# A change to a kernel

A Trainium2 kernel in raw Bass. Each change is traced through the code before it is run; then its result is given, and at the end why.

## The inputs

The reference program's inputs, by name, type and shape:

~~~text
x: float32 [8, 256, 512]
ctx_2048: float32 [8, 256, 512]
g_xattn: float32 [2]
g_ffn: float32 [2]
L0_xattn_w: float32 [512]
L0_xattn_u: float32 [512]
L0_ffn_W1: float32 [2048, 512]
L0_ffn_W2: float32 [512, 2048]
L0_ffn_W3: float32 [2048, 512]
L1_xattn_time_decay: float32 [512]
L1_xattn_time_first: float32 [512]
L1_ffn_gate_w: float32 [8, 512]
L1_ffn_w1: float32 [8, 1024, 512]
L1_ffn_w2: float32 [8, 512, 1024]
L1_ffn_w3: float32 [8, 1024, 512]
~~~

## The kernel

This version passes the check below. Parts that the changes do not touch are left out, as marked.

~~~python
from contextlib import ExitStack
import concourse.bass as bass
from concourse import mybir
F32 = mybir.dt.float32
F16 = mybir.dt.float16
I32 = mybir.dt.int32
ALU = mybir.AluOpType
ACT = mybir.ActivationFunctionType
AX = mybir.AxisListType.X
P = 128
BATCH, T, D = 8, 256, 512
TOK = BATCH * T
NT = 512
NG = TOK // NT
NB = NT // T
C = D // P
W = C * NT
H = 2048
J = H // P
E, I = 8, 1024
IC = I // P
TILES = NT // P
EPS = 1e-5
JITTER2 = 0.02
SW = 256.0
SX = 64.0
SH = 16.0
U_TOP = 80.0
SLOTS = 2 * TOK // P + E - 1
SPARE = (SLOTS - 2 * TOK // P) * P
AHEAD = 8
TURNS = 4
COLS = SLOTS + AHEAD
LIST = E * TOK + SPARE + AHEAD * P
EXPERT = 2 * C * I + IC * D
U = NT
EU = EXPERT // U
NU = E * EU
RING = 4
QUEUES = 2
ADD, SUB, MUL, MAXO = ALU.add, ALU.subtract, ALU.mult, ALU.max
UNITS = [[1, 1, 1, 2, 2, 2, 3, 1, 1, 1, 4, 5, 5, 5, 5, 5],
         [4, 4, 3, 1, 1, 2, 3, 3, 3, 4, 3, 1, 1, 2, 3, 4],
         [4, 4, 3, 1, 1, 2, 3, 3, 3, 4, 3, 1, 1, 2, 3, 4],
         [4, 4, 4, 4, 3, 3, 3, 4, 4, 4, 4, 5, 5, 5, 4, 4]]
assert sum(map(sum, UNITS)) == NU
STEPS = [("stats", 0, 0), ("r0", 0, 1), ("newton", 1, 0), ("norm", 1, 1), ("kT0", 2, 0), ("kT1", 2, 1), ("scan", 3, 0),
         ("den", 4, 0), ("ln", 4, 1), ("mix", 5, 0), ("yT0", 6, 0), ("yT1", 6, 1), ("tail", 7, 0), ("r2", 7, 1),
         ("newton2", 8, 0), ("norm2", 8, 1), ("xT0", 9, 0), ("xT1", 9, 1), ("last", 10, 0)]
BRANCHES = [("pre", 0), ("pre", 1), ("pre", 2), ("post", 0), ("pre", 3), ("post", 1), ("post", 2), ("post", 3)]
FIRST = {("pre", 1): 0, ("pre", 2): 16, ("post", 0): 24, ("pre", 3): 32, ("post", 1): 40, ("post", 2): 49}
GATES = {0: (39, 41, 43), 1: (53, 55, 57), 2: (60, 61, 62)}
PROLOGUE = ["stats", "r0", ("b", 3), ("q", 0), "newton", "norm", ("q", 3), "kT0", "kT1", ("q", 1), ("w", 0), "scan",
            ("w", 1), ("q", 2), "den", "ln", ("h", 0), "mix", ("h", 1), "yT0", "yT1", ("h", 2), "tail", "r2", ("h", 3),
            "newton2", "norm2", "xT0", "xT1", "last"]
QORDER = [u for k, u in (x for x in PROLOGUE if isinstance(x, tuple)) if k == "q"]
LATE = {0: 2, 1: 3, 2: 4, 7: 5, 8: 6, 9: 7}
EPILOGUE = [("post", NG - 1, s) for s, _, _ in STEPS] + [("post", NG - 1, s) for s in ("gate1", "gate2", "rank")]
def branch_index(kind, g):
    return BRANCHES.index((kind, g))
def posts_before(b):
    return sum(kind == "post" for kind, _ in BRANCHES[:b])
def steps_beside(g, j, place):
    n, found = J * g + j, []
    for kind, gb in BRANCHES:
        if (kind, gb) in FIRST:
            found += [(kind, gb, s) for s, d, at in STEPS if FIRST[kind, gb] + d == n and at == place]
        if kind == "post" and gb in GATES and place == 0:
            found += [(kind, gb, s) for s, at in zip(("gate1", "gate2", "rank"), GATES[gb]) if at == n]
    return found
def chunk_units(g, j):
    first = sum(map(sum, UNITS[:g])) + sum(UNITS[g][:j])
    return list(range(first, first + UNITS[g][j]))
def bank_fills():
    def of(kind, step):
        return step in ("kT0", "kT1", "yT0", "yT1", "xT0", "xT1", "rank") or (kind == "post" and step == "last")
    order = [("pre", 0, s) for s in PROLOGUE if isinstance(s, str)]
    for g in range(NG):
        for j in range(J):
            order += steps_beside(g, j, 0) + steps_beside(g, j, 1)
    return [x for x in order + EPILOGUE if of(x[0], x[2])]
FILLS = bank_fills()
def build(nc, x_tm, ctx_cm, vecs, gains, w13, w2t, gate_t, ew, had, ident,
          tri, ones16, tok_id, ebase, desc, blocks, slot_no, spare_rows, zero_rows, out):
    ctx = ExitStack()
    with ctx:
        def sb(name, shape, dt):
            return ctx.enter_context(nc.sbuf_tensor(name, shape, dt))
        def sem(name):
            return ctx.enter_context(nc.semaphore(name))
        xn_rows = nc.dram_tensor("xn_rows", (TOK + P, D), F32).ap()
        e16 = nc.dram_tensor("e16", (NU * P, 2 * U), F16).ap()
        row_list = nc.dram_tensor("row_list", (LIST, 2), I32).ap()
# ... lines 94 to 96 left out
        X = sb("X", [P, NG, TILES, D], F32)
        V = sb("V", [P, W], F32)
        A1 = sb("A1", [P, W], F32)
        E1 = sb("E1", [P, W], F32)
        SQ = sb("SQ", [P, W], F32)
        xs = sb("xs", [P, 2, 2, C, NT], F16)
        sg = sb("sg", [P, NT], F32)
        raw = sb("raw", [P, RING, U], F32)
# ... lines 105 to 109 left out
        eu = sb("eu", [P, 2, C], F32)
# ... lines 111 to 119 left out
        entry = sb("entry", [P, 2, TOK // P, 2], I32)
# ... lines 121 to 140 left out
        PS = ctx.enter_context(nc.psum_tensor("PS", [P, 8, NT], F32))
        bank = lambda n: PS[:, n, :]
        ABANK, BBANK, OUT0, S0, S1 = 0, 1, 2, 6, 7
        HBANKS = [2, 3, 4, 5, 0, 1]
        side = PS[:, S0:S0 + 2, :].rearrange("p b n -> p (b n)")
        names = """const_in hot_in idn_in gains_th dec_ready eu_ready zeroed
            w_hi w_lo q_bf q_bf3 q_hi q_lo had_out had_hi had_lo spare_in
            v_in stats_done r0_done newton_done norm_done side_full e1_done scan_done den_done ln_done rec_done
            y_done y2_done add_done xh_done xl_done kt_done raw_done
            a_done b_done sig_done s_done hid_done hh_done hl_done down_done resid_done
# ... lines 151 to 156 left out
        q_in = [sem(f"q_in{n}") for n in range(4)]
# ... lines 158 to 170 left out
        later = lambda t, c: seq(t, c)[:, :, 1:T]
        before = lambda t, c: seq(t, c)[:, :, 0:T - 1]
        half = lambda t, a: t[:, :].rearrange("p (c a t) -> p c a t", c=C, t=T)[:, :, a, :]
        flat = lambda t: t.rearrange("p r n -> p (r n)")
        xs_as = lambda h: xs[:, h, :, :, :].rearrange("p a c n -> p (a c n)").bitcast(F32)
        wstage = [xs_as(0), xg(1)] + [xg(2 + u % 2) for u in range(2, 2 * C)]
        qstage = [xg(1), xg(2), xg(3), flat(raw[:, :, :])]
        qtmp = [xs_as(1), SQ[:, :]]
        NW, NQ = 2 * C, 4
        def w_dst(u, h):
            return wj[:, 4 * (u // 2):4 * (u // 2) + 4, u % 2, h, :]
        def q_dst(u, h):
            return wj[:, bass.ds(u, 4, 4), 2, h, :]
        four = lambda t: t.rearrange("p (j d) -> p j d", d=D)
        blockv = ctx.enter_context(nc.Block())
        CONSTS = [(hads[:, :, :], had), (tris[:, :], tri), (ones1[:, :], ones16),
# ... lines 187 to 201 left out
        def _(sp):
            sp.dma_start(vec[:, :, :], vecs).then_inc(s["hot_in"], 16)
            sp.dma_start(gn[:, :], gains).then_inc(s["hot_in"], 16)
            sp.dma_start(xg(0), x_tm[0, :, :]).then_inc(x_in[0], 16)
            sp.dma_start(idn[:, :], ident).then_inc(s["idn_in"], 16)
            def load_q(u):
                sp.dma_start(qstage[u], w2t[:, 4 * u:4 * u + 4, :].rearrange("p j d -> p (j d)")).then_inc(q_in[u], 16)
            load_q(0)
            load_q(3)
            load_q(1)
            load_q(2)
            sp.dma_start(V[:, :], ctx_cm[0, :, :]).then_inc(s["v_in"], 16)
            sp.dma_start(wstage[0], w13[0, :, :]).then_inc(w_in[0], 16)
            for t, a in CONSTS:
                sp.dma_start(t, a).then_inc(s["const_in"], 16)
            sp.wait_ge(s["q_lo"], QORDER.index(0) + 1)
            sp.dma_start(wstage[1], w13[1, :, :]).then_inc(w_in[1], 16)
            sp.dma_start(row_list.rearrange("(p n) o -> p (n o)", p=P), spare_rows).then_inc(s["spare_in"], 16)
            sp.dma_start(xn_rows[TOK:TOK + P, :], zero_rows).then_inc(s["spare_in"], 16)
            sp.dma_start(out[TOK:TOK + P, :], zero_rows).then_inc(s["spare_in"], 16)
            def load_unit(u, k):
                sp.dma_start(raw[:, k % RING, :], ew[bass.ds(u * P, P), :]).then_inc(unit_in[k % RING], 16)
            def store_unit(u, k):
                sp.wait_ge(s["unit_lo"], u + 1)
                sp.dma_start(e16[bass.ds(u * P, P), :], halves[:, k % RING, :, :].rearrange("p s n -> p (s n)")).then_inc(unit_out[k % RING], 16)
            sp.wait_ge(s["q_lo"], QORDER.index(3) + 1)
            for k in range(RING):
                load_unit(k, k)
            sp.wait_ge(s["w_lo"], 2)
            sp.dma_start(xg(1), x_tm[1, :, :]).then_inc(x_in[1], 16)
            sp.wait_ge(s["q_lo"], NQ)
            for u in (2, 3):
                sp.dma_start(wstage[u], w13[u, :, :]).then_inc(w_in[u % 2], 16)
            with sp.Fori(0, NU // RING - 1, 1) as m:
                for k in range(RING):
                    store_unit(RING * m + k, k)
                    load_unit(RING * m + RING + k, k)
            for k in range(RING):
                store_unit(NU - RING + k, k)
            for k in range(RING):
                sp.wait_ge(unit_out[k], 16 * (NU // RING))
            sp.wait_ge(s["down_done"], NG * J)
            pieces = EU // 2
            wreg = w16.rearrange("p (b c n) -> p b c n", b=2, c=pieces)
            e16v = e16.rearrange("(e c u p) n -> e c p u n", e=E, c=pieces, u=2)
            for e in range(E):
                if e == 2:
                    sp.wait_ge(s["table_done"], 1)
                if e >= 2:
                    first = sp.value_load(starts[0:1, e - 2:e - 1], min_val=1, max_val=SLOTS + 1)
                    sp.wait_ge(s["slot_down"], first)
                for c in range(pieces):
                    if e * pieces + c >= QUEUES:
                        sp.wait_ge(wl[c % QUEUES], 16 * ((e * pieces + c) // QUEUES))
                    sp.dma_start(wreg[:, e % 2, c, :].rearrange("p (u n) -> p u n", u=2), e16v[e, c, :, :, :]).then_inc(wl[c % QUEUES], 16)
        @blockv.gpsimd
        def _(gp):
            chain = [0]
            def link(ins):
                chain[0] += 1
                ins.then_inc(s["gchain"], 1)
                gp.wait_ge(s["gchain"], chain[0])
            def butterflies(u):
                a, b = qstage[u], qtmp[0]
                gp.wait_ge(q_in[u], 16)
                b4 = b.rearrange("p (b a d) -> p b a d", b=2, a=2)
                a4 = a.rearrange("p (b a d) -> p b a d", b=2, a=2)
                link(gp.tensor_tensor(b4[:, :, 0, :], a4[:, :, 0, :], a4[:, :, 1, :], ADD))
                link(gp.tensor_tensor(b4[:, :, 1, :], a4[:, :, 0, :], a4[:, :, 1, :], SUB))
                link(gp.tensor_tensor(a[:, 0:2 * D], b[:, 0:2 * D], b[:, 2 * D:4 * D], ADD))
                gp.tensor_tensor(a[:, 2 * D:4 * D], b[:, 0:2 * D], b[:, 2 * D:4 * D], SUB).then_inc(s["q_bf"], 1)
                gp.wait_ge(s["q_bf"], u + 1)
            def scatter(g):
                gp.wait_ge(s["spare_in"], 48)
                gp.wait_ge(s["pos_done"], g + 1)
                gp.wait_ge(s["const_in"], 16 * len(CONSTS))
                for i in range(g * TILES, (g + 1) * TILES):
                    for k in range(2):
                        gp.indirect_dma_start(row_list, bass.IndirectOffsetOnAxis(ap=pos[:, k, i:i + 1], axis=0),
                                              entry[:, k, i, :], None).then_inc(s["scat_done"], 16)
            for u in (0, 1, 2):
                butterflies(u)
            for g in range(NG):
                scatter(g)
            gp.wait_ge(s["table_done"], 1)
            gp.wait_ge(s["scat_done"], 16 * 2 * TOK // P)
            gp.wait_ge(s["xn_out"], 16 * NG)
            gp.wait_ge(s["x3_out"], 16 * NG)
            def first_row(i):
                return gp.value_load(table[0:1, 2, bass.ds(i, 1)], min_val=0, max_val=LIST - P)
            def load_list(i, n, k):
                gp.dma_start(idxt[:, k, :], row_list[bass.ds(first_row(i), P), :]).then_inc(idx_s[k], 16)
            def load_out_list(i, par):
                gp.dma_start(outl[:, par, :], row_list[bass.ds(first_row(i), P), :]).then_inc(out_s[par], 16)
            def gather(i, n, k):
                gp.wait_ge(idx_s[k], 16 * n)
                gp.sem_inc(s["gathers"], 1)
                gp.indirect_dma_start(grow[k], None, xn_rows, bass.IndirectOffsetOnAxis(ap=idxt[:, k, 0:1], axis=0)).then_inc(row_s[k], 16)
            def add_out(i, n, par, last=False):
                if not (isinstance(i, int) and i == 0):
                    gp.wait_ge(ysto[1 - par], 16 * (n - 1 + par))
                    gp.sem_inc(s["gathers"], 1)
                if not last:
                    load_out_list(i + 1, 1 - par)
                gp.wait_ge(s["y_ready"], i + 2)
                gp.sem_inc(s["gathers"], 1)
                gp.indirect_dma_start(out, bass.IndirectOffsetOnAxis(ap=outl[:, par, 0:1], axis=0), yt[par], None, compute_op=ADD).then_inc(ysto[par], 16)
# ... lines 309 to 315 left out
            def block(i, n, k, last=False):
                if not last:
                    if not (isinstance(i, int) and i == 0):
                        gp.wait_ge(s["xT_done"], i)
                    gather(i + AHEAD - 1, n + (k > 0), (k + AHEAD - 1) % AHEAD)
                    gp.wait_ge(row_s[k], 16 * n)
                    gp.sem_inc(s["gathers"], 1)
                    load_list(i + AHEAD, n + 1, k)
                add_out(i, (AHEAD // 2) * (n - 1) + k // 2 + 1, k % 2, last)
# ... lines 325 to 338 left out
        def _(act):
            chain = [0]
            def link(ins):
                chain[0] += 1
                ins.then_inc(s["achain"], 1)
                act.wait_ge(s["achain"], chain[0])
# ... lines 345 to 353 left out
            def unit_high(u):
                act.wait_ge(unit_in[u % RING], 16 * (u // RING + 1))
                if u >= RING:
                    act.wait_ge(unit_out[u % RING], 16 * (u // RING))
                act.activation(halves[:, u % RING, 0, :], raw[:, u % RING, :], ACT.Copy, scale=SW).then_inc(s["unit_hi"], 1)
            def w_high(u):
                act.wait_ge(w_in[u % 2], 16 * (u // 2 + 1))
                act.activation(w_dst(u, 0), four(wstage[u]), ACT.Copy, scale=SW).then_inc(s["w_hi"], 1)
            def q_high(u):
                if u == 3:
                    act.wait_ge(s["q_bf3"], 1)
                else:
                    act.wait_ge(s["q_bf"], u + 1)
                act.activation(q_dst(u, 0), four(qstage[u]), ACT.Copy, scale=SW).then_inc(s["q_hi"], 1)
            def had_high(b):
                act.wait_ge(s["had_out"], 4 * b + 4)
                for a in range(4):
                    act.activation(wj[:, 4 * b + a, 2, 0, :], bank(HBANKS[(4 * b + a) % 6]), ACT.Copy, scale=float(H) ** -0.5).then_inc(s["had_hi"], 1)
            def run(kind, g, step):
                b = branch_index(kind, g)
                layer = 0 if kind == "pre" else 1
                second = step in ("r2", "norm2")
                n = 2 * b + second
                fill = FILLS.index((kind, g, step)) if (kind, g, step) in FILLS else None
                if step in ("r0", "r2"):
                    act.wait_ge(s["stats_done"], 2 * n + 2)
                    act.wait_ge(s["newton_done"], n)
# ... lines 381 to 389 left out
                elif step in ("norm", "norm2"):
# ... lines 391 to 397 left out
                    if second and kind == "post":
                        act.wait_ge(s["norm_done"], n + 1)
                        act.dma_start(xn_rows[g * NT:(g + 1) * NT, :].rearrange("(i p) d -> p i d", p=P), A1[:, :].rearrange("p (i d) -> p i d", d=D)).then_inc(s["xn_out"], 16)
                elif step in ("kT0", "kT1"):
                    a = 2 * int(step[2])
                    act.wait_ge(s["side_full"], fill + 1)
                    if a == 0:
                        act.wait_ge(s["y_done"], b)
                        if posts_before(b):
                            act.wait_ge(s["side_full"], FILLS.index(("post", posts_before(b) - 1, "last")) + 1)
                        act.wait_ge(s["eu_ready"], 2)
                    act.activation(ch(E1, a), bank(S0), ACT.Exp, bias=nm[:, layer, a:a + 1])
                    act.activation(ch(E1, a + 1), bank(S1), ACT.Exp, bias=nm[:, layer, a + 1:a + 2]).then_inc(s["e1_done"], 1)
                elif step == "ln":
                    act.wait_ge(s["den_done"], b + 1)
                    act.activation(SQ[:, :], E1[:, :], ACT.Ln).then_inc(s["ln_done"], 1)
                elif step == "mix":
                    act.wait_ge(s["ln_done"], b + 1)
                    act.activation(SQ[:, :], SQ[:, :], ACT.Exp, scale=-1.0).then_inc(s["rec_done"], 1)
                elif step in ("xT0", "xT1"):
                    a = 2 * int(step[2])
                    act.wait_ge(s["side_full"], fill + 1)
                    if kind == "pre":
                        if a == 0 and g >= 2:
                            act.wait_ge(s["b_done"], J * (g - 1))
                        act.activation(xs[:, g % 2, 0, a:a + 2, :].rearrange("p c n -> p (c n)"), side, ACT.Copy, scale=SX).then_inc(s["xh_done"], 1)
                    else:
                        act.activation(ch(E1, a, 2), side, ACT.Copy).then_inc(s["kt_done"], 1)
                elif step == "gate1":
                    act.wait_ge(s["d_done"], g + 1)
                    act.activation(q[4][:, :, :], q[4][:, :, :], ACT.Exp, scale=-1.0)
                    act.activation(q[5][:, :, :], q[5][:, :, :], ACT.Exp, scale=-1.0).then_inc(s["ex_done"], 1)
            def chunk(g, j):
# ... lines 431 to 454 left out
                if n in LATE:
                    u = LATE[n] + 1
                    if 4 <= u < NW:
                        act.wait_ge(s["w_lo"], u - 1)
                        act.dma_start(wstage[u], w13[u, :, :]).then_inc(w_in[u % 2], 16)
                if n == max(LATE) + 1:
                    for g2 in (2, 3):
                        act.wait_ge(s["w_lo"], NW - 3 + g2)
                        act.dma_start(xg(g2), x_tm[g2, :, :]).then_inc(x_in[g2], 16)
            for item in PROLOGUE:
                if isinstance(item, str):
# ... lines 466 to 507 left out
        def _(ve):
            chain = [0]
            def link(ins):
                chain[0] += 1
                ins.then_inc(s["vchain"], 1)
                ve.wait_ge(s["vchain"], chain[0])
# ... lines 514 to 527 left out
            def tile_stats(g, tiles):
                for i in tiles:
                    link(ve.bn_stats(st[:, i, :], X[:, g, i, :]))
                    ins = ve.bn_aggr(mv[:, i, :], st[:, i, :])
                ins.then_inc(s["stats_done"], 1)
            def scan(layer, dst, src, chunks):
                for a in range(NB * chunks[0], NB * (chunks[-1] + 1)):
                    c, t = a // NB, slice(a * T, (a + 1) * T)
                    ins = ve.tensor_tensor_scan(dst[:, t], dec[:, layer, c:c + 1].to_broadcast([P, T]), src[:, t], 0.0, MUL, ADD)
                link(ins)
            def add_rows(kind, g, layer, a):
                ve.wait_ge(s["side_full"], FILLS.index((kind, g, f"yT{a}")) + 1)
                xv = X[:, g, 2 * a:2 * a + 2, :].rearrange("p i d -> p (i d)")
                ve.scalar_tensor_tensor(xv, side, sc[:, layer:layer + 1], xv, MUL, ADD).then_inc(s["add_done"], 1)
                ve.wait_ge(s["add_done"], 2 * branch_index(kind, g) + a + 1)
                tile_stats(g, (2 * a, 2 * a + 1))
            def run(kind, g, step):
                b = branch_index(kind, g)
                layer = 0 if kind == "pre" else 1
                second = step.endswith("2")
                n = 2 * b + second
                fill = FILLS.index((kind, g, step)) if (kind, g, step) in FILLS else None
                if step == "stats":
                    if kind == "pre":
                        ve.wait_ge(x_in[g], 16)
# ... lines 553 to 561 left out
                    link(ve.tensor_scalar(tmp, tmp, -0.5, 1.5, MUL, ADD))
                    link(ve.tensor_tensor(rs, tmp, r0, MUL))
                    ve.scalar_tensor_tensor(nb, mv[:, :, 0], -1.0, rs, MUL, MUL).then_inc(s["newton_done"], 1)
                elif step == "kT0":
                    ve.wait_ge(s["v_in"], 16 * (b + 1))
                    ve.wait_ge(s["e1_done"], 2 * b + 1)
                    link(ve.tensor_tensor(ch(V, 0, 2), ch(E1, 0, 2), ch(V, 0, 2), MUL))
                    scan(layer, SQ, E1, (0, 1))
                elif step == "scan":
                    ve.wait_ge(s["e1_done"], 2 * b + 2)
                    link(ve.tensor_tensor(ch(V, 2, 2), ch(E1, 2, 2), ch(V, 2, 2), MUL))
                    scan(layer, SQ, E1, (2, 3))
                    scan(layer, A1, V, (0, 1))
                elif step == "den":
                    scan(layer, A1, V, (2, 3))
                    for c in range(C):
                        ins = ve.scalar_tensor_tensor(later(E1, c), later(E1, c), eu[:, layer, c:c + 1], before(SQ, c), MUL, ADD)
                    ins.then_inc(s["den_done"], 1)
                    for c in (0, 1):
                        ve.scalar_tensor_tensor(later(V, c), later(V, c), eu[:, layer, c:c + 1], before(A1, c), MUL, ADD)
                elif step == "mix":
                    for c in (2, 3):
                        ins = ve.scalar_tensor_tensor(later(V, c), later(V, c), eu[:, layer, c:c + 1], before(A1, c), MUL, ADD)
                    link(ins)
                    ve.wait_ge(s["den_done"], b + 1)
                    ve.wait_ge(s["rec_done"], b + 1)
                    link(ve.tensor_tensor(E1[:, :], E1[:, :], SQ[:, :], MUL))
                    link(ve.scalar_tensor_tensor(SQ[:, :], E1[:, :], -2.0, SQ[:, :], ADD, MUL))
                    ve.tensor_tensor(half(V, 0), half(V, 0), half(SQ, 0), MUL).then_inc(s["y_done"], 1)
                elif step == "yT0":
                    ve.tensor_tensor(half(V, 1), half(V, 1), half(SQ, 1), MUL).then_inc(s["y2_done"], 1)
                    add_rows(kind, g, layer, 0)
                elif step == "tail":
                    add_rows(kind, g, layer, 1)
                elif step in ("xT0", "last") and kind == "pre":
                    a = 0 if step == "xT0" else 2
                    ve.wait_ge(s["xh_done"], 2 * g + a // 2 + 1)
                    f = lambda h: xs[:, g % 2, h, a:a + 2, :].rearrange("p c n -> p (c n)")
                    ve.scalar_tensor_tensor(f(1), side, SX, f(0), MUL, SUB).then_inc(s["xl_done"], 1)
                elif step == "last" and kind == "post":
                    ve.wait_ge(s["side_full"], fill + 1)
                    ve.tensor_copy(q[0][:, :, :], side[:, 0:TILES * E].rearrange("p (i e) -> p i e", e=E)).then_inc(s["raw_done"], 1)
                elif step == "gate1":
                    wide_e = lambda t: t.rearrange("p (i o) -> p i o", o=1).to_broadcast([P, TILES, E])
                    wide_i = lambda t: t.rearrange("p (o e) -> p o e", o=1).to_broadcast([P, TILES, E])
                    tt = lambda o, a, bb, op: link(ve.tensor_tensor(o, a, bb, op))
                    lg, oh1, oh2, ml, d1, d2, keep1, keep2, f, tmp = (t[:, :, :] for t in q)
                    mx1, mx2, w_, sm = (t[:, :] for t in r4)
                    ve.wait_ge(s["raw_done"], g + 1)
                    def top(src, mx, oh):
                        link(ve.tensor_reduce(mx, src, AX, MAXO))
                        tt(tmp, src, wide_e(mx), ALU.is_equal)
                        tt(tmp, tmp, wide_i(dsc[:, :]), MUL)
                        link(ve.tensor_reduce(w_, tmp, AX, MAXO))
                        tt(oh, wide_e(w_), wide_i(dsc[:, :]), ALU.is_equal)
                    ve.wait_ge(s["const_in"], 16 * len(CONSTS))
                    top(lg, mx1, oh1)
                    link(ve.scalar_tensor_tensor(ml, oh1, -3e38, lg, MUL, ADD))
                    top(ml, mx2, oh2)
                    tt(d1, wide_e(mx1), lg, SUB)
                    tt(d2, wide_e(mx2), ml, SUB)
                    link(ve.scalar_tensor_tensor(f, lg, -1.0, lg, MUL, MAXO))
# ... lines 624 to 639 left out
                        link(ve.tensor_reduce(sm, d, AX, ADD))
                        link(ve.reciprocal(sm, sm))
                        link(ve.tensor_scalar(entry_w[:, k, g * TILES:(g + 1) * TILES, 1], sm, sc[:, 3:4], None, MUL))
                elif step == "rank":
                    ve.wait_ge(s["side_full"], fill + 1)
                    rk = side[:, 0:TILES * E].rearrange("p (i e) -> p i e", e=E)
                    wide_i = lambda t: t.rearrange("p (o e) -> p o e", o=1).to_broadcast([P, TILES, E])
                    _, oh1, oh2, _, _, _, _, _, f, tmp = (t[:, :, :] for t in q)
# ... lines 648 to 654 left out
                    ins.then_inc(s["pos_done"], 1)
                    ve.wait_ge(s["pos_done"], g + 1)
            def butterflies(u):
                a, b = qstage[u], qtmp[1]
                ve.wait_ge(q_in[u], 16)
                b4 = b.rearrange("p (b a d) -> p b a d", b=2, a=2)
                a4 = a.rearrange("p (b a d) -> p b a d", b=2, a=2)
                link(ve.tensor_tensor(b4[:, :, 0, :], a4[:, :, 0, :], a4[:, :, 1, :], ADD))
                link(ve.tensor_tensor(b4[:, :, 1, :], a4[:, :, 0, :], a4[:, :, 1, :], SUB))
                link(ve.tensor_tensor(a[:, 0:2 * D], b[:, 0:2 * D], b[:, 2 * D:4 * D], ADD))
                ve.tensor_tensor(a[:, 2 * D:4 * D], b[:, 0:2 * D], b[:, 2 * D:4 * D], SUB).then_inc(s["q_bf3"], 1)
                ve.wait_ge(s["q_bf3"], 1)
            def q_low(u):
                ve.wait_ge(s["q_hi"], QORDER.index(u) + 1)
                ve.scalar_tensor_tensor(q_dst(u, 1), four(qstage[u]), SW, q_dst(u, 0), MUL, SUB).then_inc(s["q_lo"], 1)
            def w_low(u):
                ve.wait_ge(s["w_hi"], u + 1)
                ve.scalar_tensor_tensor(w_dst(u, 1), four(wstage[u]), SW, w_dst(u, 0), MUL, SUB).then_inc(s["w_lo"], 1)
            def had_low(b):
                for a in range(4):
                    ve.wait_ge(s["had_hi"], 4 * b + a + 1)
                    ve.scalar_tensor_tensor(wj[:, 4 * b + a, 2, 1, :], bank(HBANKS[(4 * b + a) % 6]), float(H) ** -0.5, wj[:, 4 * b + a, 2, 0, :], MUL, SUB).then_inc(s["had_lo"], 1)
            def unit_low(u):
                ve.wait_ge(s["unit_hi"], u + 1)
                ve.scalar_tensor_tensor(halves[:, u % RING, 1, :], raw[:, u % RING, :], SW, halves[:, u % RING, 0, :], MUL, SUB).then_inc(s["unit_lo"], 1)
# ... lines 680 to 701 left out
            def resid(g):
                ve.wait_ge(s["down_done"], J * (g + 1))
                o = PS[:, OUT0:OUT0 + TILES, :].rearrange("p b n -> p (b n)")
                ve.scalar_tensor_tensor(xg(g), o, sc[:, 2:3], xg(g), MUL, ADD).then_inc(s["resid_done"], 1)
                ve.wait_ge(s["resid_done"], g + 1)
# ... lines 707 to 748 left out
            def hidden(i):
                ve.wait_ge(s["sil_done"], i + 1)
                ve.tensor_tensor(sil[0], sil[0], h1, MUL).then_inc(s["g1_done"], 1)
                ve.wait_ge(s["g1_done"], i + 1)
                ve.wait_ge(s["up_done"], i + 1)
                if not (isinstance(i, int) and i == 0):
                    ve.wait_ge(s["aT_used"], i)
                    ve.wait_ge(s["aTl_done"], i)
                ve.scalar_tensor_tensor(sil[1], sil[0], SH / (SW * SX) ** 2, h3, MUL, MUL).then_inc(s["act_done"], 1)
            def rows_low(i, par):
                ve.wait_ge(s["xT_used"], i + 1)
                ve.scalar_tensor_tensor(xTt[par][:, 1, :, :], xTp, SX, xTt[par][:, 0, :, :], MUL, SUB).then_inc(s["xTl_done"], 1)
            def hidden_low(i, par):
                ve.wait_ge(s["aT_used"], i + 1)
                ve.tensor_tensor(hid[par][:, :, 1, :], act8, hid[par][:, :, 0, :], SUB).then_inc(s["aTl_done"], 1)
            def evac_y(i, n, par):
                ve.wait_ge(s["slot_down"], i + 2)
                ve.wait_ge(out_s[par], 16 * n)
                ve.tensor_scalar(yt[par], bank(6 + par), outl_w[:, par, 1:2], None, MUL).then_inc(s["y_ready"], 1)
# ... lines 768 to 770 left out
            def block(i, n, par):
                hidden(i)
                if not (isinstance(i, int) and i == SLOTS - 1):
                    rows_low(i + 1, 1 - par)
                if not (isinstance(i, int) and i < 2):
                    if not (isinstance(i, int) and i < 4):
                        ve.wait_ge(ysto[par], 16 * (n - 1))
                    evac_y(i - 2, n, par)
                hidden_low(i, par)
# ... lines 780 to 789 left out
        def _(te):
            PAIRS = ((0, 0), (0, 1), (1, 0))
# ... lines 792 to 837 left out
            def up(g, j):
                n = J * g + j
                for bk, w, sem_, free in ((ABANK, 0, "a_done", "s_done"), (BBANK, 1, "b_done", "hid_done")):
                    if n:
                        te.wait_ge(s[free], n)
                    for k, (a, b) in enumerate(PAIRS):
                        for c in range(C):
                            ins = te.matmul(bank(bk), wj[:, j, w, a, c * P:(c + 1) * P], xs[:, g % 2, b, c, :],
                                            start=(k == 0 and c == 0), stop=(k == 2 and c == C - 1))
                    ins.then_inc(s[sem_], 1)
            def down(g, j):
                n = J * g + j
                te.wait_ge(s["hl_done"], n + 1)
                if j == 0 and g >= 1:
                    te.wait_ge(s["resid_done"], g)
                for i in range(TILES):
                    for k, (a, b) in enumerate(PAIRS):
                        ins = te.matmul(bank(OUT0 + i), hs[:, n % 2, b, i * P:(i + 1) * P], wj[:, j, 2, a, :],
                                        start=j == 0 and k == 0, stop=j == J - 1 and k == 2)
                ins.then_inc(s["down_done"], 1)
# ... lines 858 to 895 left out
            ROWS_FIRST = ((0, 0), (0, 1), (1, 0))
            def rows_t(i, n, k):
                te.wait_ge(row_s[k], 16 * n)
                if not (isinstance(i, int) and i == 0):
                    te.wait_ge(s["xTl_done"], i)
                for c in range(C):
                    ins = te.transpose(bank(4)[:, c * P:(c + 1) * P], grow[k][:, c * P:(c + 1) * P], idn[:, :])
                    if isinstance(i, int) and i == 0 and c == 0:
                        ins.then_inc(s["slot_down"], 1)
                ins.then_inc(s["xT_done"], 1)
            def weights_of(off, unit, half):
                return w16[:, bass.ds(off + (2 * unit + half) * U, U)]
# ... lines 908 to 923 left out
            def experts_down(i, n, k, off, after=None):
                te.wait_ge(hidT[k], 16 * n)
                if not (isinstance(i, int) and i < 2):
                    te.wait_ge(s["y_ready"], i)
                for c in range(IC):
                    for m, (b, a) in enumerate(ROWS_FIRST):
                        ins = te.matmul(bank(6 + k % 2), aTt[k][:, b, c, :], weights_of(off, 2 * C * I // U + c, a),
                                        start=(c == 0 and m == 0), stop=(c == IC - 1 and m == 2))
                    if c == IC // 2 and after:
                        after()
                ins.then_inc(s["slot_down"], 1)
# ... lines 935 to 962 left out
def kernel(**inputs):
# ... lines 964 to 967 left out
    def channel_major(v):
        return v.reshape(NG, NB, T, C, P).transpose(0, 4, 3, 1, 2).reshape(NG, P, W)
    def cols(v):
        return v.reshape(C, P).T
    def rows_first(w, chunks):
        return w.T.reshape(chunks, P, w.shape[0]).transpose(1, 0, 2)
    def quarters(w):
        return w.reshape(4, 4, P, C, P).transpose(1, 4, 0, 3, 2).reshape(4, P, 4 * D)
# ... lines 976 to 1008 left out
    args = [nc.dram_tensor(n, v.shape, mybir.dt.from_np(v.dtype), kind="ExternalInput").ap() for n, v in arrays.items()]
    out = nc.dram_tensor("out", (TOK + P, D), F32, kind="ExternalOutput").ap()
# ... lines 1011 to 1014 left out
~~~

## The check

Each version is built for the chip and then run in the instruction-level simulator with its race detector on. The run must end, and the outputs must be finite and agree with the reference within bounds. A version can fail by a data race, a semaphore race, a deadlock, NaN or inf, wrong values, a read of memory that it has not written, or a refusal by the build. The simulator fills memory that was never written with NaN and refuses most reads of bytes that still belong to an earlier tile. The race detector takes semaphore waits and drains, with what follows from them, as order. Queue order serves between TensorE's matmuls and transposes, except in the row-tile case below; on another engine it does not order a compute instruction's write after an earlier compute instruction's read, whatever the distance. It also counts as data races, when nothing orders them, two engines on one PSUM bank and 32-partition quadrant, reads included; two matmuls from different row tiles of one tiling mode into one bank and quadrant; and two Pool instructions in which different Q7 cores both read or both write the same 16 partitions, the cores being counted from each operand's start partition. A wait on an engine's compute instruction covers its earlier compute instructions. Most reads of SBUF or PSUM bytes last written under another tensor's name are refused, padding included.

## Change 1, to the kernel above

~~~diff
--- before.py
+++ after.py
@@ -39,23 +39,27 @@
 RING = 4
 QUEUES = 2
 ADD, SUB, MUL, MAXO = ALU.add, ALU.subtract, ALU.mult, ALU.max
-UNITS = [[1, 1, 1, 2, 2, 2, 3, 1, 1, 1, 4, 5, 5, 5, 5, 5],
-         [4, 4, 3, 1, 1, 2, 3, 3, 3, 4, 3, 1, 1, 2, 3, 4],
-         [4, 4, 3, 1, 1, 2, 3, 3, 3, 4, 3, 1, 1, 2, 3, 4],
-         [4, 4, 4, 4, 3, 3, 3, 4, 4, 4, 4, 5, 5, 5, 4, 4]]
+UNITS = [[2, 2, 2, 2, 0, 0, 4, 3, 3, 6, 3, 2, 5, 5, 2, 2],
+         [0, 0, 6, 3, 3, 3, 5, 2, 2, 0, 4, 6, 3, 6, 5, 5],
+         [0, 0, 2, 0, 4, 6, 0, 3, 3, 5, 2, 2, 0, 4, 6, 3],
+         [6, 1, 5, 0, 2, 2, 0, 4, 3, 3, 6, 6, 5, 3, 4, 6]]
 assert sum(map(sum, UNITS)) == NU
-STEPS = [("stats", 0, 0), ("r0", 0, 1), ("newton", 1, 0), ("norm", 1, 1), ("kT0", 2, 0), ("kT1", 2, 1), ("scan", 3, 0),
-         ("den", 4, 0), ("ln", 4, 1), ("mix", 5, 0), ("yT0", 6, 0), ("yT1", 6, 1), ("tail", 7, 0), ("r2", 7, 1),
-         ("newton2", 8, 0), ("norm2", 8, 1), ("xT0", 9, 0), ("xT1", 9, 1), ("last", 10, 0)]
+STEPS = [("stats", 0, 0), ("r0", 0, 0), ("newton", 0, 0), ("norm", 1, 0), ("kT0", 1, 1), ("e0", 2, 0), ("k0", 2, 0),
+         ("kT1", 2, 1), ("e1", 3, 0), ("k1", 3, 0), ("den", 4, 0), ("ln", 4, 1), ("rec", 5, 0), ("num", 5, 0), ("mix", 6, 0),
+         ("yT0", 6, 1), ("add0", 7, 0), ("yT1", 7, 1), ("add1", 8, 0), ("r2", 8, 0), ("newton2", 8, 0), ("norm2", 8, 1),
+         ("xT0", 9, 0), ("xh0", 9, 0), ("xl0", 9, 0), ("xT1", 9, 1), ("xh1", 10, 0), ("xl1", 10, 0), ("last", 10, 1),
+         ("raw", 11, 0)]
 BRANCHES = [("pre", 0), ("pre", 1), ("pre", 2), ("post", 0), ("pre", 3), ("post", 1), ("post", 2), ("post", 3)]
-FIRST = {("pre", 1): 0, ("pre", 2): 16, ("post", 0): 24, ("pre", 3): 32, ("post", 1): 40, ("post", 2): 49}
-GATES = {0: (39, 41, 43), 1: (53, 55, 57), 2: (60, 61, 62)}
-PROLOGUE = ["stats", "r0", ("b", 3), ("q", 0), "newton", "norm", ("q", 3), "kT0", "kT1", ("q", 1), ("w", 0), "scan",
-            ("w", 1), ("q", 2), "den", "ln", ("h", 0), "mix", ("h", 1), "yT0", "yT1", ("h", 2), "tail", "r2", ("h", 3),
-            "newton2", "norm2", "xT0", "xT1", "last"]
+FIRST = {("pre", 1): 0, ("pre", 2): 11, ("post", 0): 20, ("pre", 3): 30, ("post", 1): 39, ("post", 2): 49}
+GATE_STEPS = [("gate1", 0), ("gate1b", 0), ("rank", 1), ("ranked", 0), ("gate2", 0)]
+GATES = {0: (31, 32, 34, 35, 38), 1: (50, 51, 53, 54, 56), 2: (60, 61, 61, 62, 62)}
+PROLOGUE = ["stats", "r0", "newton", "norm", ("b", 0), "kT0", "e0", "k0", "kT1", ("q", 0), "e1", "k1", ("b", 3), ("q", 3),
+            ("b", 1), "den", "ln", ("q", 1), "rec", ("b", 2), ("q", 2), "num", ("w", 0), "mix", ("h", 0), "yT0", "add0",
+            ("h", 1), "yT1", "add1", "r2", "newton2", ("w", 1), "norm2", ("h", 2), "xT0", "xh0", "xl0", "xT1", "xh1",
+            "xl1", ("h", 3)]
 QORDER = [u for k, u in (x for x in PROLOGUE if isinstance(x, tuple)) if k == "q"]
-LATE = {0: 2, 1: 3, 2: 4, 7: 5, 8: 6, 9: 7}
-EPILOGUE = [("post", NG - 1, s) for s, _, _ in STEPS] + [("post", NG - 1, s) for s in ("gate1", "gate2", "rank")]
+LATE = {1: 2, 2: 3, 4: 4, 7: 5, 9: 6, 10: 7}
+EPILOGUE = [("post", NG - 1, s) for s, _, _ in STEPS] + [("post", NG - 1, s) for s, _ in GATE_STEPS]
 def branch_index(kind, g):
     return BRANCHES.index((kind, g))
 def posts_before(b):
@@ -65,8 +69,8 @@
     for kind, gb in BRANCHES:
         if (kind, gb) in FIRST:
             found += [(kind, gb, s) for s, d, at in STEPS if FIRST[kind, gb] + d == n and at == place]
-        if kind == "post" and gb in GATES and place == 0:
-            found += [(kind, gb, s) for s, at in zip(("gate1", "gate2", "rank"), GATES[gb]) if at == n]
+        if kind == "post" and gb in GATES:
+            found += [(kind, gb, s) for (s, p), at in zip(GATE_STEPS, GATES[gb]) if at == n and p == place]
     return found
 def chunk_units(g, j):
     first = sum(map(sum, UNITS[:g])) + sum(UNITS[g][:j])
@@ -144,7 +148,7 @@
         HBANKS = [2, 3, 4, 5, 0, 1]
         side = PS[:, S0:S0 + 2, :].rearrange("p b n -> p (b n)")
         names = """const_in hot_in idn_in gains_th dec_ready eu_ready zeroed
-            w_hi w_lo q_bf q_bf3 q_hi q_lo had_out had_hi had_lo spare_in
+            w_hi w_lo q_bf q_hi q_lo had_out had_hi had_lo spare_in
             v_in stats_done r0_done newton_done norm_done side_full e1_done scan_done den_done ln_done rec_done
             y_done y2_done add_done xh_done xl_done kt_done raw_done
             a_done b_done sig_done s_done hid_done hh_done hl_done down_done resid_done
@@ -175,7 +179,7 @@
         xs_as = lambda h: xs[:, h, :, :, :].rearrange("p a c n -> p (a c n)").bitcast(F32)
         wstage = [xs_as(0), xg(1)] + [xg(2 + u % 2) for u in range(2, 2 * C)]
         qstage = [xg(1), xg(2), xg(3), flat(raw[:, :, :])]
-        qtmp = [xs_as(1), SQ[:, :]]
+        qtmp = xs_as(1)
         NW, NQ = 2 * C, 4
         def w_dst(u, h):
             return wj[:, 4 * (u // 2):4 * (u // 2) + 4, u % 2, h, :]
@@ -256,21 +260,6 @@
                     sp.dma_start(wreg[:, e % 2, c, :].rearrange("p (u n) -> p u n", u=2), e16v[e, c, :, :, :]).then_inc(wl[c % QUEUES], 16)
         @blockv.gpsimd
         def _(gp):
-            chain = [0]
-            def link(ins):
-                chain[0] += 1
-                ins.then_inc(s["gchain"], 1)
-                gp.wait_ge(s["gchain"], chain[0])
-            def butterflies(u):
-                a, b = qstage[u], qtmp[0]
-                gp.wait_ge(q_in[u], 16)
-                b4 = b.rearrange("p (b a d) -> p b a d", b=2, a=2)
-                a4 = a.rearrange("p (b a d) -> p b a d", b=2, a=2)
-                link(gp.tensor_tensor(b4[:, :, 0, :], a4[:, :, 0, :], a4[:, :, 1, :], ADD))
-                link(gp.tensor_tensor(b4[:, :, 1, :], a4[:, :, 0, :], a4[:, :, 1, :], SUB))
-                link(gp.tensor_tensor(a[:, 0:2 * D], b[:, 0:2 * D], b[:, 2 * D:4 * D], ADD))
-                gp.tensor_tensor(a[:, 2 * D:4 * D], b[:, 0:2 * D], b[:, 2 * D:4 * D], SUB).then_inc(s["q_bf"], 1)
-                gp.wait_ge(s["q_bf"], u + 1)
             def scatter(g):
                 gp.wait_ge(s["spare_in"], 48)
                 gp.wait_ge(s["pos_done"], g + 1)
@@ -279,8 +268,6 @@
                     for k in range(2):
                         gp.indirect_dma_start(row_list, bass.IndirectOffsetOnAxis(ap=pos[:, k, i:i + 1], axis=0),
                                               entry[:, k, i, :], None).then_inc(s["scat_done"], 16)
-            for u in (0, 1, 2):
-                butterflies(u)
             for g in range(NG):
                 scatter(g)
             gp.wait_ge(s["table_done"], 1)
@@ -360,10 +347,7 @@
                 act.wait_ge(w_in[u % 2], 16 * (u // 2 + 1))
                 act.activation(w_dst(u, 0), four(wstage[u]), ACT.Copy, scale=SW).then_inc(s["w_hi"], 1)
             def q_high(u):
-                if u == 3:
-                    act.wait_ge(s["q_bf3"], 1)
-                else:
-                    act.wait_ge(s["q_bf"], u + 1)
+                act.wait_ge(s["q_bf"], QORDER.index(u) + 1)
                 act.activation(q_dst(u, 0), four(qstage[u]), ACT.Copy, scale=SW).then_inc(s["q_hi"], 1)
             def had_high(b):
                 act.wait_ge(s["had_out"], 4 * b + 4)
@@ -374,7 +358,6 @@
                 layer = 0 if kind == "pre" else 1
                 second = step in ("r2", "norm2")
                 n = 2 * b + second
-                fill = FILLS.index((kind, g, step)) if (kind, g, step) in FILLS else None
                 if step in ("r0", "r2"):
                     act.wait_ge(s["stats_done"], 2 * n + 2)
                     act.wait_ge(s["newton_done"], n)
@@ -398,9 +381,9 @@
                     if second and kind == "post":
                         act.wait_ge(s["norm_done"], n + 1)
                         act.dma_start(xn_rows[g * NT:(g + 1) * NT, :].rearrange("(i p) d -> p i d", p=P), A1[:, :].rearrange("p (i d) -> p i d", d=D)).then_inc(s["xn_out"], 16)
-                elif step in ("kT0", "kT1"):
-                    a = 2 * int(step[2])
-                    act.wait_ge(s["side_full"], fill + 1)
+                elif step in ("e0", "e1"):
+                    a = 2 * int(step[1])
+                    act.wait_ge(s["side_full"], FILLS.index((kind, g, "kT" + step[1])) + 1)
                     if a == 0:
                         act.wait_ge(s["y_done"], b)
                         if posts_before(b):
@@ -411,19 +394,19 @@
                 elif step == "ln":
                     act.wait_ge(s["den_done"], b + 1)
                     act.activation(SQ[:, :], E1[:, :], ACT.Ln).then_inc(s["ln_done"], 1)
-                elif step == "mix":
+                elif step == "rec":
                     act.wait_ge(s["ln_done"], b + 1)
                     act.activation(SQ[:, :], SQ[:, :], ACT.Exp, scale=-1.0).then_inc(s["rec_done"], 1)
-                elif step in ("xT0", "xT1"):
+                elif step in ("xh0", "xh1"):
                     a = 2 * int(step[2])
-                    act.wait_ge(s["side_full"], fill + 1)
+                    act.wait_ge(s["side_full"], FILLS.index((kind, g, "xT" + step[2])) + 1)
                     if kind == "pre":
                         if a == 0 and g >= 2:
                             act.wait_ge(s["b_done"], J * (g - 1))
                         act.activation(xs[:, g % 2, 0, a:a + 2, :].rearrange("p c n -> p (c n)"), side, ACT.Copy, scale=SX).then_inc(s["xh_done"], 1)
                     else:
                         act.activation(ch(E1, a, 2), side, ACT.Copy).then_inc(s["kt_done"], 1)
-                elif step == "gate1":
+                elif step == "gate1b":
                     act.wait_ge(s["d_done"], g + 1)
                     act.activation(q[4][:, :, :], q[4][:, :, :], ACT.Exp, scale=-1.0)
                     act.activation(q[5][:, :, :], q[5][:, :, :], ACT.Exp, scale=-1.0).then_inc(s["ex_done"], 1)
@@ -457,9 +440,9 @@
                     if 4 <= u < NW:
                         act.wait_ge(s["w_lo"], u - 1)
                         act.dma_start(wstage[u], w13[u, :, :]).then_inc(w_in[u % 2], 16)
-                if n == max(LATE) + 1:
-                    for g2 in (2, 3):
-                        act.wait_ge(s["w_lo"], NW - 3 + g2)
+                    if u >= NW - 1:
+                        g2 = u - 5
+                        act.wait_ge(s["w_lo"], u)
                         act.dma_start(xg(g2), x_tm[g2, :, :]).then_inc(x_in[g2], 16)
             for item in PROLOGUE:
                 if isinstance(item, str):
@@ -535,6 +518,10 @@
                     c, t = a // NB, slice(a * T, (a + 1) * T)
                     ins = ve.tensor_tensor_scan(dst[:, t], dec[:, layer, c:c + 1].to_broadcast([P, T]), src[:, t], 0.0, MUL, ADD)
                 link(ins)
+            def bonus(layer, dst, sums, chunks):
+                for c in chunks:
+                    ins = ve.scalar_tensor_tensor(later(dst, c), later(dst, c), eu[:, layer, c:c + 1], before(sums, c), MUL, ADD)
+                return ins
             def add_rows(kind, g, layer, a):
                 ve.wait_ge(s["side_full"], FILLS.index((kind, g, f"yT{a}")) + 1)
                 xv = X[:, g, 2 * a:2 * a + 2, :].rearrange("p i d -> p (i d)")
@@ -546,7 +533,6 @@
                 layer = 0 if kind == "pre" else 1
                 second = step.endswith("2")
                 n = 2 * b + second
-                fill = FILLS.index((kind, g, step)) if (kind, g, step) in FILLS else None
                 if step == "stats":
                     if kind == "pre":
                         ve.wait_ge(x_in[g], 16)
@@ -562,62 +548,58 @@
                     link(ve.tensor_scalar(tmp, tmp, -0.5, 1.5, MUL, ADD))
                     link(ve.tensor_tensor(rs, tmp, r0, MUL))
                     ve.scalar_tensor_tensor(nb, mv[:, :, 0], -1.0, rs, MUL, MUL).then_inc(s["newton_done"], 1)
-                elif step == "kT0":
+                elif step == "k0":
                     ve.wait_ge(s["v_in"], 16 * (b + 1))
                     ve.wait_ge(s["e1_done"], 2 * b + 1)
                     link(ve.tensor_tensor(ch(V, 0, 2), ch(E1, 0, 2), ch(V, 0, 2), MUL))
                     scan(layer, SQ, E1, (0, 1))
-                elif step == "scan":
+                elif step == "k1":
                     ve.wait_ge(s["e1_done"], 2 * b + 2)
                     link(ve.tensor_tensor(ch(V, 2, 2), ch(E1, 2, 2), ch(V, 2, 2), MUL))
                     scan(layer, SQ, E1, (2, 3))
-                    scan(layer, A1, V, (0, 1))
+                    bonus(layer, E1, SQ, (0, 1))
                 elif step == "den":
-                    scan(layer, A1, V, (2, 3))
-                    for c in range(C):
-                        ins = ve.scalar_tensor_tensor(later(E1, c), later(E1, c), eu[:, layer, c:c + 1], before(SQ, c), MUL, ADD)
-                    ins.then_inc(s["den_done"], 1)
-                    for c in (0, 1):
-                        ve.scalar_tensor_tensor(later(V, c), later(V, c), eu[:, layer, c:c + 1], before(A1, c), MUL, ADD)
-                elif step == "mix":
-                    for c in (2, 3):
-                        ins = ve.scalar_tensor_tensor(later(V, c), later(V, c), eu[:, layer, c:c + 1], before(A1, c), MUL, ADD)
-                    link(ins)
+                    bonus(layer, E1, SQ, (2, 3)).then_inc(s["den_done"], 1)
+                    scan(layer, A1, V, (0, 1, 2))
+                elif step == "num":
+                    scan(layer, A1, V, (3,))
+                    link(bonus(layer, V, A1, range(C)))
                     ve.wait_ge(s["den_done"], b + 1)
                     ve.wait_ge(s["rec_done"], b + 1)
                     link(ve.tensor_tensor(E1[:, :], E1[:, :], SQ[:, :], MUL))
+                elif step == "mix":
                     link(ve.scalar_tensor_tensor(SQ[:, :], E1[:, :], -2.0, SQ[:, :], ADD, MUL))
                     ve.tensor_tensor(half(V, 0), half(V, 0), half(SQ, 0), MUL).then_inc(s["y_done"], 1)
-                elif step == "yT0":
                     ve.tensor_tensor(half(V, 1), half(V, 1), half(SQ, 1), MUL).then_inc(s["y2_done"], 1)
-                    add_rows(kind, g, layer, 0)
-                elif step == "tail":
-                    add_rows(kind, g, layer, 1)
-                elif step in ("xT0", "last") and kind == "pre":
-                    a = 0 if step == "xT0" else 2
+                elif step in ("add0", "add1"):
+                    add_rows(kind, g, layer, int(step[3]))
+                elif step in ("xl0", "xl1") and kind == "pre":
+                    a = 2 * int(step[2])
                     ve.wait_ge(s["xh_done"], 2 * g + a // 2 + 1)
                     f = lambda h: xs[:, g % 2, h, a:a + 2, :].rearrange("p c n -> p (c n)")
                     ve.scalar_tensor_tensor(f(1), side, SX, f(0), MUL, SUB).then_inc(s["xl_done"], 1)
-                elif step == "last" and kind == "post":
-                    ve.wait_ge(s["side_full"], fill + 1)
+                elif step == "raw" and kind == "post":
+                    ve.wait_ge(s["side_full"], FILLS.index((kind, g, "last")) + 1)
                     ve.tensor_copy(q[0][:, :, :], side[:, 0:TILES * E].rearrange("p (i e) -> p i e", e=E)).then_inc(s["raw_done"], 1)
-                elif step == "gate1":
+                elif step in ("gate1", "gate1b"):
                     wide_e = lambda t: t.rearrange("p (i o) -> p i o", o=1).to_broadcast([P, TILES, E])
                     wide_i = lambda t: t.rearrange("p (o e) -> p o e", o=1).to_broadcast([P, TILES, E])
                     tt = lambda o, a, bb, op: link(ve.tensor_tensor(o, a, bb, op))
                     lg, oh1, oh2, ml, d1, d2, keep1, keep2, f, tmp = (t[:, :, :] for t in q)
                     mx1, mx2, w_, sm = (t[:, :] for t in r4)
-                    ve.wait_ge(s["raw_done"], g + 1)
                     def top(src, mx, oh):
                         link(ve.tensor_reduce(mx, src, AX, MAXO))
                         tt(tmp, src, wide_e(mx), ALU.is_equal)
                         tt(tmp, tmp, wide_i(dsc[:, :]), MUL)
                         link(ve.tensor_reduce(w_, tmp, AX, MAXO))
                         tt(oh, wide_e(w_), wide_i(dsc[:, :]), ALU.is_equal)
-                    ve.wait_ge(s["const_in"], 16 * len(CONSTS))
-                    top(lg, mx1, oh1)
-                    link(ve.scalar_tensor_tensor(ml, oh1, -3e38, lg, MUL, ADD))
-                    top(ml, mx2, oh2)
+                    if step == "gate1":
+                        ve.wait_ge(s["raw_done"], g + 1)
+                        ve.wait_ge(s["const_in"], 16 * len(CONSTS))
+                        top(lg, mx1, oh1)
+                        link(ve.scalar_tensor_tensor(ml, oh1, -3e38, lg, MUL, ADD))
+                        top(ml, mx2, oh2)
+                        return
                     tt(d1, wide_e(mx1), lg, SUB)
                     tt(d2, wide_e(mx2), ml, SUB)
                     link(ve.scalar_tensor_tensor(f, lg, -1.0, lg, MUL, MAXO))
@@ -640,8 +622,8 @@
                         link(ve.tensor_reduce(sm, d, AX, ADD))
                         link(ve.reciprocal(sm, sm))
                         link(ve.tensor_scalar(entry_w[:, k, g * TILES:(g + 1) * TILES, 1], sm, sc[:, 3:4], None, MUL))
-                elif step == "rank":
-                    ve.wait_ge(s["side_full"], fill + 1)
+                elif step == "ranked":
+                    ve.wait_ge(s["side_full"], FILLS.index((kind, g, "rank")) + 1)
                     rk = side[:, 0:TILES * E].rearrange("p (i e) -> p i e", e=E)
                     wide_i = lambda t: t.rearrange("p (o e) -> p o e", o=1).to_broadcast([P, TILES, E])
                     _, oh1, oh2, _, _, _, _, _, f, tmp = (t[:, :, :] for t in q)
@@ -655,15 +637,15 @@
                     ins.then_inc(s["pos_done"], 1)
                     ve.wait_ge(s["pos_done"], g + 1)
             def butterflies(u):
-                a, b = qstage[u], qtmp[1]
+                a, b = qstage[u], qtmp
                 ve.wait_ge(q_in[u], 16)
                 b4 = b.rearrange("p (b a d) -> p b a d", b=2, a=2)
                 a4 = a.rearrange("p (b a d) -> p b a d", b=2, a=2)
                 link(ve.tensor_tensor(b4[:, :, 0, :], a4[:, :, 0, :], a4[:, :, 1, :], ADD))
                 link(ve.tensor_tensor(b4[:, :, 1, :], a4[:, :, 0, :], a4[:, :, 1, :], SUB))
                 link(ve.tensor_tensor(a[:, 0:2 * D], b[:, 0:2 * D], b[:, 2 * D:4 * D], ADD))
-                ve.tensor_tensor(a[:, 2 * D:4 * D], b[:, 0:2 * D], b[:, 2 * D:4 * D], SUB).then_inc(s["q_bf3"], 1)
-                ve.wait_ge(s["q_bf3"], 1)
+                ve.tensor_tensor(a[:, 2 * D:4 * D], b[:, 0:2 * D], b[:, 2 * D:4 * D], SUB).then_inc(s["q_bf"], 1)
+                ve.wait_ge(s["q_bf"], QORDER.index(u) + 1)
             def q_low(u):
                 ve.wait_ge(s["q_hi"], QORDER.index(u) + 1)
                 ve.scalar_tensor_tensor(q_dst(u, 1), four(qstage[u]), SW, q_dst(u, 0), MUL, SUB).then_inc(s["q_lo"], 1)
~~~

### Trace

1. The hunks, in order.
- `UNITS`, `STEPS`, `FIRST`, `GATE_STEPS`, `GATES`, `PROLOGUE`, `LATE` and `EPILOGUE` change the order of work. The gate order goes from gate1, gate2, rank to gate1, gate1b, rank, ranked, gate2.
- `steps_beside`: gate steps get a place.
- `names`: `q_bf3` goes. `qtmp` becomes `xs_as(1)` only.
- gpsimd: `chain`, `link` and `butterflies` are removed.
- `q_high` waits for `q_bf` by `QORDER`.
- act `run`: e0/e1, rec, xh0/xh1 and gate1b split off (E1, SQ, xs, side).
- act `chunk`: the loads of `xg(2)` and `xg(3)` move into the `LATE` branch.
- ve: `bonus` is added, and k0, k1, den, num, mix, add0/1, xl0/1, raw, gate1/gate1b and ranked are rearranged (E1, SQ, A1, V, q, entry, `pos_done`).
- ve `butterflies`: now counts `q_bf`.

2. `UNITS`. The rows sum to 43, 53, 40 and 56, which is 192. EXPERT = 8192 + 4096 = 12288, EU = 24 and NU = 192, so the assert holds. An empty chunk gives an empty list; a chunk of 6 needs ring reuse inside it, as a chunk of 5 already did with RING 4. The interleaving inside `chunk` is left out.

3. Butterflies. Does the `q_bf` count match the order? `PROLOGUE` has b 0, 3, 1, 2 and q 0, 3, 1, 2, so QORDER = [0, 3, 1, 2]. `q_high(1)` waits for 3, and the third butterfly is `("b", 1)`. Each butterfly ends with `ve.wait_ge(s["q_bf"], QORDER.index(u) + 1)`. `qtmp` holds 2·4·512 F16 values, 8192 bytes, or 2048 F32 values, so the shapes fit. All users are now on one engine and linked. SP's waits `q_lo` ≥ 1 (for `xg(1)`) and ≥ 2 (for raw) still name units 0 and 3.

4. `LATE` loads. n=2: u=4 waits `w_lo` 3, that is w_low(2), before rewriting `xg(2)`. n=4: u=5 waits 4. n=7: u=6 waits 5. n=9: u=7 waits 6, then g2 = 2 waits 7, so w_low(6) has read `xg(2)`. n=10: u=8 makes no w load, and g2 = 3 waits 8. Branch pre 2 reads `x_in[2]` at n=11. Units 2 and 3 land at n=1 and 2, ahead of j=4. The n=9 wait needs w_low(6) of the same chunk; its place in ve's chunk is left out, so no fault is charged there.

5. Fills of the side banks. Does each consumer precede the next fill?
- First trips, pre 1: kT0 at 1.1, e0 at 2.0, kT1 at 2.1, e1 at 3.0, yT0 at 6.1, add0 at 7.0, yT1 at 7.1, add1 at 8.0, xT0/xh0/xl0 at 9.0, xT1 at 9.1, xh1/xl1 at 10.0.
- Middle: post 0 fills last at 30.1 and consumes raw at 31.0; pre 3 fills kT0 at 31.1. Rank at 34.1 is consumed by ranked at 35.0, before pre 3's yT0 at 36.1.
- Last: post 2 has raw and gate1 at 60.0, gate1b at 61.0, rank at 61.1, ranked at 62.0.
No fill stands between another fill and its consumer. The body of `side_free` is left out.

6. Attention steps on ve. In k1, `bonus(layer, E1, SQ, (0, 1))` reads SQ chunks scanned and linked in k0, and overwrites E1 already read by linked instructions. In den the chunk 3 instruction increments `den_done`, which covers the earlier bonuses, so `ln` may write SQ. `scan(layer, A1, V, (0, 1, 2))` runs a = 0..5, and `(3,)` runs 6 and 7. A1 is free because k1 waited for `e1_done` 2b+2, behind kT1. In num the scan links before bonus changes V, bonus is linked, and `rec_done` precedes E1·SQ. Mix links SQ before both halves of V. These orders stand on explicit waits, which the Trainium skill asks for in its VectorE page, where a same-engine read after write is not made safe by the pipeline drain.

7. E1 across branches. e0 of pre 3 (b=4) waits `y_done` 4 and `side_full` of post 0's last, at 30.1, before its write at 32.0. That closes it.

8. gate1 and gate1b. gate1 returns after `top(ml, mx2, oh2)`; gate1b goes on with `tt(d1, wide_e(mx1), lg, SUB)`. Act waits `d_done` under gate1b, and mx1, mx2 and ml persist in q and r4. Rank follows, with oh1 and oh2 written. Whether gate2 needs `f` or `tmp`, which ranked also names, lies in lines left out.

9. The move of gate2 behind ranked. Who relied on the old order? gate2 ends with `link(ve.tensor_scalar(entry_w[:, k, g * TILES:(g + 1) * TILES, 1], sm, sc[:, 3:4], None, MUL))`, the routing weight in word 1 of each entry. Ranked ends with `ins.then_inc(s["pos_done"], 1)`. The reader is gpsimd's `scatter(g)`, with `entry[:, k, i, :]` as the source, both words. Its waits are `spare_in` 48, `pos_done` g+1 and `const_in`; nothing else.

10. By hand for g = 0. Before: gate1 at 39, gate2 at 41, rank at 43. `pos_done` reaches 1 after the weights, and the wait on it covers them. After: ranked at n=35 raises `pos_done` to 1, and gate2 runs on ve at n=38. From n=35 on, gpsimd may issue the 8 indirect DMAs over i = 0..3 and k = 0, 1, reading `entry[:, k, 0:4, :]`. At n=38 ve writes word 1 of the same 4 × 2 entries.

11. Is there any order between them? Backwards: ve would have to wait for `scat_done` before gate2's write; gpsimd is its only printed waiter, and the ve lines around the write show no such wait. Forwards: gpsimd would need a semaphore raised at or after gate2, and `scatter` waits for none. `GATES[1]` has ranked at 54 and gate2 at 56, and `GATES[2]` has both at 62 with ranked first. `EPILOGUE` also takes `GATE_STEPS` in order. All four groups are open.

12. Is `entry_w` the same memory as `entry`? Its definition is left out, but it is indexed with entry's own [2, TOK // P, 2] layout, and the weights have no other visible way into the row list. `outl_w[:, par, 1:2]` later takes word 1 of the loaded list as a weight. So the views must share bytes for the passing kernel to carry weights at all.

13. Remaining places. The removed gpsimd `link` has no printed user left. xh0's write of xs half 0 follows w_low(0) through newton2, norm2 and the xT0 fill. `xl1` replaces the pre branch's "last", and raw replaces the post branch's.

14. Weighing. The scatter's read of `entry` and gate2's write of the weight are unordered in every group, since `pos_done` no longer covers gate2. Stale or unwritten weights would follow in the numbers, but the unordered pair is the fault itself and is met first by the race detector. Unseen chunk interleaving could cause a hang, with less support. The forecast is a data race on `entry`.

Verdict before the run: it fails with a data race (chance of passing: 5 in 100).

### Result

The version failed with a data race.

~~~text
RaceCondition: Single-core race (core 0)
WRITE(entry) without proper synchronization with prior op READ(entry) that updates scat_done to 16, but this WRITE only waited on scat_done >= 0. The prior op is SDMA packets on SWDGE queue 0 (qPoolDynamic) engines 0,1,2,3,4,5,6,7,8,9,10,11,12,13,14,15 (#0 on engine 0).
Prior Instruction I-440 :  PL DMACopy out=[dt.int32@row_list_set:[[2, 18304], [1, 2]]] in=[dt.int32@entry_set:[[64, 128], [1, 2]], dt.int32@pos_set:[[32, 128], [1, 1]], R[Pool_last_index_438]] queue=qPoolDynamic mode=Copy oob_is_err=True cce_op=AluOpType.bypass single_packet=False ant_dge_precooked=False  update:S[scat_done]+=16
Current Instruction I-4842 : DVE TensorScalarPtr wait:S[vchain]>=172 out=[dt.float32@entry_set+1:[[64, 128], [2, 4]]] in=[dt.float32@r4_3_set:[[4, 128], [1, 4]], dt.float32@sc_set+3:[[4, 128], [1, 1]]] op0=AluOpType.mult reverse0=False op1=AluOpType.bypass reverse1=False apply_transpose=False is_tensor_scalar_addr=False is_scalar_tensor_tensor=False is_tensor_tensor_scan=False negate_second_output=False  update:S[vchain]++1
~~~

## Trying a fix

Steps 9 to 11: I-440 is the scatter's read of `entry`, raising `scat_done` to 16; I-4842 is gate2's DVE write of word 1. A repair must make `scatter` wait for both weight writes. A separate semaphore does this in all four groups and keeps gate2 behind ranked.

~~~diff
--- before.py
+++ after.py
@@ -149,5 +149,5 @@
         side = PS[:, S0:S0 + 2, :].rearrange("p b n -> p (b n)")
         names = """const_in hot_in idn_in gains_th dec_ready eu_ready zeroed
-            w_hi w_lo q_bf q_hi q_lo had_out had_hi had_lo spare_in
+            w_hi w_lo q_bf q_hi q_lo had_out had_hi had_lo spare_in weights_done
             v_in stats_done r0_done newton_done norm_done side_full e1_done scan_done den_done ln_done rec_done
             y_done y2_done add_done xh_done xl_done kt_done raw_done
@@ -264,4 +264,5 @@
                 gp.wait_ge(s["spare_in"], 48)
                 gp.wait_ge(s["pos_done"], g + 1)
+                gp.wait_ge(s["weights_done"], 2 * g + 2)
                 gp.wait_ge(s["const_in"], 16 * len(CONSTS))
                 for i in range(g * TILES, (g + 1) * TILES):
@@ -622,5 +623,6 @@
                         link(ve.tensor_reduce(sm, d, AX, ADD))
                         link(ve.reciprocal(sm, sm))
-                        link(ve.tensor_scalar(entry_w[:, k, g * TILES:(g + 1) * TILES, 1], sm, sc[:, 3:4], None, MUL))
+                        ve.tensor_scalar(entry_w[:, k, g * TILES:(g + 1) * TILES, 1], sm, sc[:, 3:4], None, MUL).then_inc(s["weights_done"], 1)
+                        ve.wait_ge(s["weights_done"], 2 * g + k + 1)
                 elif step == "ranked":
                     ve.wait_ge(s["side_full"], FILLS.index((kind, g, "rank")) + 1)
~~~

Each group raises `weights_done` twice, so the count 2g+2 orders both weight writes before that group's scatter, and the vector engine's own wait still protects `sm`. The count 2g+k+1 assumes that the left-out loop header takes k = 0 before k = 1. A value that gate2 needs and ranked overwrites in `f` or `tmp`, or a fault in left-out chunk lines, could now show. These risks are smaller than the support for the repair. Chance of passing: 80 in 100.

The patched version passed the check.

The pass confirms that two counts of `weights_done` per group order the weight writes before the scatter, and that the guessed loop order, k = 0 before k = 1, holds; the patched version was not run on a chip. It cures the fault and keeps gate2 behind ranked. What it gives up is a scatter that starts before gate2 ends, which the missing order alone had allowed.

## Why change 1 failed

A DMA that needs a written value may read it only behind a wait or an explicit drain that covers that write. `scatter(g)` reads both words of each entry, and its only wait on the gate steps is `pos_done`. In the kernel before the change gate2 came ahead of rank on the same engine, so the increment of `pos_done` covered the linked weight writes.

A chip could be harmed too: an old word 1 can enter `row_list`. The Trainium skill's DMA page says that a semaphore wait happens on the issuing sequencer before dispatch, and no such wait covered the weight. The numeric damage was not run.

The trace in hindsight. Steps 9 to 11 decided it, by listing what `pos_done` used to cover and finding no other order.

Step 12 inferred from use that `entry_w` shares bytes with `entry`, its definition being left out; the message settles it with `dt.float32@entry_set+1`. Step 11 judged ve's waits from partly left-out gate2 lines; `scat_done >= 0` settles that the write stood behind no wait for the scatter. Step 9 took the last gate lines as gate2's, though its branch header is unprinted; the race and the pass agree with that.

The doubts about unseen `chunk` and `side_free` lines in steps 2, 4 and 5, and about `f` and `tmp` in step 8, could not all be settled by the failing run, which the race stopped. The patched version keeps `UNITS`, `STEPS`, `GATES` and `LATE` as the change set them, and it passed, so none of them hid a fault that the check finds.

To carry over. When steps on one engine are reordered around a semaphore increment, list every read and write that the increment used to cover, and check that each access behind its wait that conflicts with one of them, DMA sources included, is still ordered after it, by that wait or by another.
